# Shared PSUM banks handed out in rotation, expert products paired two tiles to a bank, and the projection, statistics and row-start work moved within the unit schedule

A Trainium2 kernel in raw Bass, reviewed for correctness before it was run.

## The reference

~~~python
import numpy as np
import jax
import jax.numpy as jnp
def _softmax(x, axis=-1):
    return jax.nn.softmax(x, axis=axis)
def _gelu(x):
    return jax.nn.gelu(x, approximate=True)
def _silu(x):
    return jax.nn.silu(x)
def _sigmoid(x):
    return jax.nn.sigmoid(x)
def _layernorm(x, axis=-1, eps=1e-05):
    m = jnp.mean(x, axis=axis, keepdims=True)
    v = jnp.var(x, axis=axis, keepdims=True)
    return (x - m) / jnp.sqrt(v + eps)
def _scatter_add(tgt, idx, src, axis=0):
    return tgt.at[idx].add(src)
def _segment_sum(src, seg, n):
    return jax.ops.segment_sum(src, seg, n)
kernel_name = 'mk_prb_d1_jaxref_r4_1e84d6'
def setup_inputs(seed: int=0):
    np.random.seed(seed)
    _w = jnp.asarray
    def _L0_attn_setup():
        import jax, jax.numpy as jnp
        import numpy as np
        N_HEADS = 16
        HEAD_DIM = 64
        ROPE_THETA = 10000.0
        EPS = 1e-06
        def _rmsnorm(x, w):
            rms = jnp.sqrt(jnp.mean(jnp.square(x), axis=-1, keepdims=True) + EPS)
            return x / rms * w
        def _rope(x, cos, sin):
            x1, x2 = jnp.split(x, 2, axis=-1)
            return jnp.concatenate([x1 * cos - x2 * sin, x1 * sin + x2 * cos], axis=-1)
        key = jax.random.key(seed)
        ks = jax.random.split(key, 3)
        B, T, C = (2, 512, 256)
        x = jax.random.normal(ks[0], (B, T, C), dtype=jnp.float32)
        wqkv = jax.random.normal(ks[1], (3 * N_HEADS * HEAD_DIM, C), dtype=jnp.float32) * C ** (-0.5)
        wo = jax.random.normal(ks[2], (C, N_HEADS * HEAD_DIM), dtype=jnp.float32) * (N_HEADS * HEAD_DIM) ** (-0.5)
        q_norm_w = jnp.ones((HEAD_DIM,), dtype=jnp.float32)
        k_norm_w = jnp.ones((HEAD_DIM,), dtype=jnp.float32)
        return {'x': x, 'wqkv': wqkv, 'wo': wo, 'q_norm_w': q_norm_w, 'k_norm_w': k_norm_w}
    _L0_attn_in = _L0_attn_setup()
    def _L0_ffn_setup():
        import jax, jax.numpy as jnp
        import numpy as np
        B, S, H, E = (2, 2048, 256, 8)
        SCALE = 0.5
        key = jax.random.key(seed)
        k1, k2 = jax.random.split(key)
        x = jax.random.normal(k1, (B, S, H), dtype=jnp.float32)
        gate_w = jax.random.normal(k2, (E, H), dtype=jnp.float32) * 0.02
        coeff = SCALE * (1.0 + 0.05 * jnp.arange(E, dtype=jnp.float32))
        expert_w = coeff[:, None, None] * jnp.eye(H, dtype=jnp.float32)
        return {'x': x, 'gate_w': gate_w, 'expert_w': expert_w}
    _L0_ffn_in = _L0_ffn_setup()
    _d = {'L0_attn_x': _L0_attn_in['x'], 'L0_attn_wqkv': _L0_attn_in['wqkv'], 'L0_attn_wo': _L0_attn_in['wo'], 'L0_attn_q_norm_w': _L0_attn_in['q_norm_w'], 'L0_attn_k_norm_w': _L0_attn_in['k_norm_w'], 'L0_ffn_gate_w': _L0_ffn_in['gate_w'], 'L0_ffn_expert_w': _L0_ffn_in['expert_w']}
    _x0 = _d['L0_attn_x']
    _d['L0_attn_x'] = jax.random.normal(jax.random.fold_in(jax.random.key(seed), 1), (16, 512, 256), dtype=_x0.dtype)
    del _x0
    return _d
def reference(L0_attn_x, L0_attn_wqkv, L0_attn_wo, L0_attn_q_norm_w, L0_attn_k_norm_w, L0_ffn_gate_w, L0_ffn_expert_w):
    def _L0_attn_ref(x, wqkv, wo, q_norm_w, k_norm_w):
        import jax, jax.numpy as jnp
        import numpy as np
        N_HEADS = 16
        HEAD_DIM = 64
        ROPE_THETA = 10000.0
        EPS = 1e-06
        def _rmsnorm(x, w):
            rms = jnp.sqrt(jnp.mean(jnp.square(x), axis=-1, keepdims=True) + EPS)
            return x / rms * w
        def _rope(x, cos, sin):
            x1, x2 = jnp.split(x, 2, axis=-1)
            return jnp.concatenate([x1 * cos - x2 * sin, x1 * sin + x2 * cos], axis=-1)
        B, T, C = x.shape
        H, D = (N_HEADS, HEAD_DIM)
        qkv = jnp.einsum('btc,oc->bto', x, wqkv)
        q, k, v = jnp.split(qkv, 3, axis=-1)
        def to_heads(t):
            return t.reshape(B, T, H, D).transpose(0, 2, 1, 3)
        q, k, v = (to_heads(q), to_heads(k), to_heads(v))
        q = _rmsnorm(q, q_norm_w)
        k = _rmsnorm(k, k_norm_w)
        inv_freq = 1.0 / ROPE_THETA ** (jnp.arange(0, D, 2, dtype=jnp.float32) / D)
        freqs = jnp.arange(T, dtype=jnp.float32)[:, None] * inv_freq
        cos, sin = (jnp.cos(freqs), jnp.sin(freqs))
        q = _rope(q, cos, sin)
        k = _rope(k, cos, sin)
        scale = D ** (-0.5)
        attn = jnp.einsum('bhtd,bhsd->bhts', q, k) * scale
        causal = jnp.tril(jnp.ones((T, T), dtype=bool))
        attn = jnp.where(causal, attn, -jnp.inf)
        attn = jax.nn.softmax(attn.astype(jnp.float32), axis=-1).astype(q.dtype)
        out = jnp.einsum('bhts,bhsd->bhtd', attn, v)
        out = out.transpose(0, 2, 1, 3).reshape(B, T, H * D)
        return jnp.einsum('bte,ce->btc', out, wo)
    def _L0_ffn_ref(x, gate_w, expert_w):
        import jax, jax.numpy as jnp
        import numpy as np
        B, S, H, E = (2, 2048, 256, 8)
        SCALE = 0.5
        scores = jnp.einsum('bsh,eh->bse', x, gate_w)
        chosen = jnp.argmax(scores, axis=-1)
        onehot = jax.nn.one_hot(chosen, gate_w.shape[0], dtype=x.dtype)
        expert_out = jnp.einsum('bsh,efh->bsef', x, expert_w)
        return x + jnp.einsum('bsef,bse->bsf', expert_out, onehot)
    x = L0_attn_x
    xn = _layernorm(x, axis=-1)
    x = x + _L0_attn_ref(xn, L0_attn_wqkv, L0_attn_wo, L0_attn_q_norm_w, L0_attn_k_norm_w) + _L0_ffn_ref(xn, L0_ffn_gate_w, L0_ffn_expert_w)
    return x
_drawn_inputs = setup_inputs
def setup_inputs(seed=0):
    import zlib
    import numpy as np
    out = dict(_drawn_inputs(seed))
    spreads = {'L0_attn_q_norm_w': (1.0, 0.6), 'L0_attn_k_norm_w': (1.0, 0.6)}
    factors = {}
    for name, (base, spread) in spreads.items():
        noise = np.random.default_rng([zlib.crc32(name.encode()), seed]).standard_normal(out[name].shape)
        drawn = base * np.exp(spread * noise) if base else spread * noise
        out[name] = jnp.asarray(drawn.astype(out[name].dtype))
    for name, factor in factors.items():
        out[name] = (out[name] * factor).astype(out[name].dtype)
    return out
~~~

## The kernel before

This version passed the check below.

~~~python
from contextlib import ExitStack
import numpy as np
import concourse.bass as bass
from concourse import mybir
from concourse.alu_op_type import AluOpType as ALU
ACT = mybir.ActivationFunctionType
AX = mybir.AxisListType
F32 = mybir.dt.float32
F32R = mybir.dt.float32r
BF16 = mybir.dt.bfloat16
U32 = mybir.dt.uint32
P = 128
HEADS = 16
D = 64
HEADS_OF_PAIR = 2
PAIRS = HEADS // HEADS_OF_PAIR
SCALE = D ** -0.5
RMS_EPS = 1e-6
LN_EPS = 1e-5
MASKED = -1e30
TERMS = ((0, 0), (0, 1), (1, 0))
ITEMS = (1, 3, 2, 0)
QKV_BANKS = (0, 1, 2, 0)
INV_BANK = 1
EXPERT_BANKS = (2, 0, 1, 2)
KT_BANK, QT_BANK, PROJ_BANK = 0, 1, 2
XT_BANKS = (0, 1)
KT_BANK_XT, QT_BANK_XT, PROJ_BANK_XT = 2, 0, 1
STATS_PAIR = 5
XT_PAIR = 6
START_PAIR = 7
class Seen:
    def __init__(self, eng):
        self.eng, self.n = eng, {}
    def __call__(self, sem, by=1):
        self.n[sem] = self.n.get(sem, 0) + by
        return self.n[sem]
def block_program(nc, x, wqkv_t, wo_t, norm_w, rope_cos, rope_sin, expert_t, out):
    B, T, C = x.shape
    NT = T // P
    NC = C // P
    E = expert_t.shape[2]
    PW = 2 * D
    U = B * PAIRS
    assert PW == P and E == PAIRS and C == 2 * P and T == 512
    x_rows = x.rearrange("b (t p) c -> b p t c", p=P)
    out_rows = out.rearrange("b (t p) c -> b p t c", p=P)
    with ExitStack() as ctx:
        def sb(name, shape, dt=F32):
            return ctx.enter_context(nc.sbuf_tensor(name, shape, dt))
        def sem(name):
            return ctx.enter_context(nc.semaphore(name))
        w_qkv = sb("w_qkv", [P, 2, NC, E + PAIRS * 3 * PW], F32R)
        w_exp = sb("w_exp", [P, 2, NC, E, C], F32R)
        w_out = sb("w_out", [P, 2, PAIRS, C], F32R)
        t_cos = sb("t_cos", [P, NT, 2, D])
        t_sin = sb("t_sin", [P, NT, 2, D])
        nw = sb("nw", [P, 2, D])
        ident = sb("ident", [P, P])
        ident_b = sb("ident_b", [P, P], BF16)
        mask_b = sb("mask_b", [P, P], BF16)
        expert_no = sb("expert_no", [P, E])
        expert_no_i = sb("expert_no_i", [P, E], mybir.dt.int32)
        neg_half = sb("neg_half", [P, 2, 4])
        xin = sb("xin", [P, NT, C])
        xn = sb("xn", [P, NT, C])
        acc = sb("acc", [P, 2, NT, C])
        xn_t = sb("xn_t", [P, 2, 2, NC, T], F32R)
        ln_stat = sb("ln_stat", [P, NT, 6])
        ln_mv = sb("ln_mv", [P, NT, 2])
        ln_ve = sb("ln_ve", [P, NT])
        ln_rstd = sb("ln_rstd", [P, NT])
        top = sb("top", [P, NT, 8])
        top_i = sb("top_i", [P, NT, 8], U32)
        chosen = sb("chosen", [P, NT])
        onehot = sb("onehot", [P, NT, E])
        scores_g = sb("scores_g", [P, NT, E])
        qk_cos = sb("qk_cos", [P, 2, 2 * PW])
        qk_sin = sb("qk_sin", [P, 2, 2 * PW])
        qk_rot = sb("qk_rot", [P, NT, 2 * PW])
        qk_sq = sb("qk_sq", [P, 2, 4, D + 1])
        ss = sb("ss", [P, NT, 4])
        rms_inv = sb("rms_inv", [P, NT, 4])
        v = sb("v", [P, 3, NT, PW])
        q_t = sb("q_t", [P, 2, T], F32R)
        k_t = sb("k_t", [P, 2, T], F32R)
        prob = sb("prob", [P, 2, 2, T])
        prob_t = sb("prob_t", [P, 2, NT, T])
        neg_max = sb("neg_max", [P, NT, 2])
        row_sum = sb("row_sum", [P, 2, NT, 2])
        sum_inv = sb("sum_inv", [P, NT, 2])
        row_inv = sb("row_inv", [P, NT, 2, D])
        inv_t = sb("inv_t", [P, T])
        o_n = sb("o_n", [P, T])
        o_t = sb("o_t", [P, 2, 4, T], F32R)
        ps_g = [ctx.enter_context(nc.psum_tensor(f"ps_g{i}", [P, 512], F32)) for i in range(3)]
        ps_s = ctx.enter_context(nc.psum_tensor("ps_s", [P, 2, 512], F32))
        ps_p = ctx.enter_context(nc.psum_tensor("ps_p", [P, 2, 512], F32))
        ps_o = ctx.enter_context(nc.psum_tensor("ps_o", [P, 512], F32))
        s_consts_dve = sem("s_consts_dve")
        s_iota_dve = sem("s_iota_dve")
        s_pool_self = sem("s_pool_self")
        s_dve_self = sem("s_dve_self")
        s_masks_pe = sem("s_masks_pe")
        s_weights_pe = sem("s_weights_pe")
        w_loaded = [sem(f"w_loaded{i}") for i in range(2)]
        s_w_free = sem("s_w_free")
        s_x_loaded = sem("s_x_loaded")
        s_x_free = sem("s_x_free")
        s_var_pool = sem("s_var_pool")
        s_rstd_dve = sem("s_rstd_dve")
        s_xn_pe = sem("s_xn_pe")
        s_xt = sem("s_xt")
        s_xt_hi = sem("s_xt_hi")
        s_xt_lo = sem("s_xt_lo")
        s_gate = sem("s_gate")
        s_qkv = sem("s_qkv")
        s_sums = sem("s_sums")
        s_v = sem("s_v")
        s_products = sem("s_products")
        s_rot = sem("s_rot")
        s_scaled = sem("s_scaled")
        s_qk_t = sem("s_qk_t")
        s_qk_hi = sem("s_qk_hi")
        s_qk_lo = sem("s_qk_lo")
        s_scores = sem("s_scores")
        s_max = sem("s_max")
        s_prob = sem("s_prob")
        s_pt = sem("s_pt")
        s_prob_t = sem("s_prob_t")
        s_inv = sem("s_inv")
        s_inv_ps = sem("s_inv_ps")
        s_inv_t = sem("s_inv_t")
        s_o = sem("s_o")
        s_o_n = sem("s_o_n")
        s_o_hi = sem("s_o_hi")
        s_o_lo = sem("s_o_lo")
        s_expert = sem("s_expert")
        s_expert_added = sem("s_expert_added")
        s_proj = sem("s_proj")
        s_proj_added = sem("s_proj_added")
        s_out_stored = sem("s_out_stored")
        block = ctx.enter_context(nc.Block())
        units = range(-1, U + 3)
        def live(u):
            return 0 <= u < U
        def pair_of(u):
            return u % PAIRS
        def batch_of(u):
            return u // PAIRS
        def gate_cols(u):
            return E if pair_of(u) == 0 else 0
        def tile(t):
            return slice(t * P, (t + 1) * P)
        def width(k):
            return (ITEMS[k] + 1) * P
        def turns_x(u):
            return pair_of(u) == XT_PAIR and 0 <= batch_of(u) and batch_of(u) + 1 < B
        def qk_banks(u):
            return (KT_BANK_XT, QT_BANK_XT) if turns_x(u) else (KT_BANK, QT_BANK)
        def projection(u):
            if not 3 <= u < U + 3:
                return None
            group, half = divmod(u - 3, 2)
            return group, half, PROJ_BANK_XT if turns_x(u) else PROJ_BANK
        chunk = 2 * P * NT * 2
        staged = prob_t[:, :, :, :].rearrange("p a t n -> p (a t n)")
        def weight_chunks():
            cols = PAIRS * 3 * PW // 2
            for c in range(NC):
                for at, n in ((0, E + cols), (E + cols, cols)):
                    yield w_qkv[:, :, c, at:at + n], wqkv_t[:, c, at:at + n]
            for c in range(NC):
                yield (w_exp[:, :, c, :, :].rearrange("p a e n -> p a (e n)"),
                       expert_t[:, c, :, :].rearrange("p e n -> p (e n)"))
            yield (w_out[:, :, :, :].rearrange("p a h n -> p a (h n)"), wo_t.rearrange("p h n -> p (h n)"))
        @block.sync
        def _(sp):
            for dst, src in ((xin[:, :, :], x_rows[0]), (nw[:, :, :], norm_w), (t_cos[:, :, 0, :], rope_cos),
                             (t_sin[:, :, 0, :], rope_sin)):
                sp.dma_start(dst, src).then_inc(s_consts_dve, 16)
            for n, (dst, src) in enumerate(weight_chunks()):
                if n >= 2:
                    sp.wait_ge(s_w_free, n - 1)
                at = (n % 2) * chunk
                sp.dma_start(staged[:, at:at + src.free_size()], src).then_inc(w_loaded[n % 2], 16)
            for b in range(B + 1):
                if 0 < b:
                    for half in range(2):
                        rows = slice(2 * half, 2 * half + 2)
                        sp.wait_ge(s_proj_added, PAIRS * (b - 1) + PAIRS - 1 + half)
                        sp.dma_start(out_rows[b - 1][:, rows, :], acc[:, (b - 1) % 2, rows, :]).then_inc(s_out_stored, 16)
                if b + 1 < B:
                    sp.wait_ge(s_x_free, b + 1)
                    sp.dma_start(xin[:, :, :], x_rows[b + 1]).then_inc(s_x_loaded, 16)
            sp.wait_ge(s_out_stored, 16 * 2 * B)
        @block.gpsimd
        def _(pool):
            seen = Seen(pool)
            pool.memset(ident[:, :], 0.0)
            pool.memset(ident_b[:, :], 0.0)
            pool.memset(mask_b[:, :], 0.0)
            pool.memset(neg_half[:, :, :], -0.5)
            pool.memset(qk_sq[:, :, :, D:D + 1], D * RMS_EPS)
            pool.iota(expert_no_i[:, :], [[1, E]], base=0, channel_multiplier=0).then_inc(s_pool_self, 1)
            pool.wait_ge(s_pool_self, seen(s_pool_self))
            for m in (ident, ident_b):
                pool.affine_select(out=m[:, :], in_=m[:, :], compare_op=ALU.not_equal, fill=1.0,
                                   base=0, pattern=[[-1, P]], channel_multiplier=1)
            pool.affine_select(out=mask_b[:, :], in_=mask_b[:, :], compare_op=ALU.is_ge, fill=MASKED,
                               base=0, pattern=[[-1, P]], channel_multiplier=1).then_inc(s_masks_pe, 1)
            pool.tensor_copy(expert_no[:, :], expert_no_i[:, :]).then_inc(s_iota_dve, 1)
            def row_deviations(b):
                pool.wait_ge(s_var_pool, b + 1)
                pool.tensor_tensor(ln_rstd[:, :], ln_ve[:, :], neg_half[:, 0, :], ALU.pow).then_inc(s_rstd_dve, 1)
            def rotate(u, t):
                cos, sin, rot = [y.rearrange("p (h two d) -> p h two d", two=2, d=D // 2)
                                 for y in (qk_cos[:, t % 2, :], qk_sin[:, t % 2, :], qk_rot[:, t, :])]
                pool.wait_ge(s_products, NT * u + t + 1)
                for a in range(2):
                    r = pool.tensor_tensor(rot[:, :, a, :], cos[:, :, a, :], sin[:, :, 1 - a, :], ALU.add)
                r.then_inc(s_rot, 1)
            def scale(u, ts):
                pool.wait_ge(s_sums, NT * u + ts[-1] + 1)
                pool.tensor_tensor(rms_inv[:, ts[0]:ts[-1] + 1, :], ss[:, ts[0]:ts[-1] + 1, :], neg_half[:, :, :],
                                   ALU.pow).then_inc(s_pool_self, 1)
                pool.wait_ge(s_pool_self, seen(s_pool_self))
                for t in ts:
                    rot = qk_rot[:, t, :].rearrange("p (n d) -> p n d", d=D)
                    r = pool.tensor_tensor(rot, rot, rms_inv[:, t, :].unsqueeze(2).to_broadcast([P, 4, D]), ALU.mult)
                return r
            def unit(u):
                if live(u + 1):
                    if u >= 0:
                        pool.wait_ge(s_qk_t, 2 * (u + 1))
                    rotate(u + 1, 0)
                    rotate(u + 1, 1)
                    scale(u + 1, (0, 1))
                    rotate(u + 1, 2)
                    rotate(u + 1, 3)
                    scale(u + 1, (2, 3)).then_inc(s_scaled, 1)
                if live(u) and pair_of(u) == STATS_PAIR and batch_of(u) + 1 < B:
                    row_deviations(batch_of(u) + 1)
            row_deviations(0)
            for u in units:
                unit(u)
        @block.scalar
        def _(act):
            def take_xt(b):
                for c in range(NC):
                    act.wait_ge(s_xt, NC * b + c + 1)
                    act.activation(xn_t[:, b % 2, 0, c, :], ps_g[XT_BANKS[c]][:, :], ACT.Copy).then_inc(s_xt_hi, 1)
            def take_qkv(u, t):
                gate = gate_cols(u)
                ps = ps_g[QKV_BANKS[t]][:, gate:]
                n = NT * u + t
                act.wait_ge(s_qkv, n + 1)
                if n >= 2:
                    act.wait_ge(s_sums, n - 1)
                act.activation(qk_sq[:, t % 2, :, 0:D], ps[:, 0:2 * PW].rearrange("p (n d) -> p n d", d=D), ACT.Square)
                if gate:
                    act.activation(scores_g[:, t, :], ps_g[QKV_BANKS[t]][:, 0:E], ACT.Copy).then_inc(s_gate, 1)
                act.activation(v[:, u % 3, t, :], ps[:, 2 * PW:3 * PW], ACT.Copy).then_inc(s_v, 1)
            def take_qk(u):
                for n, (dst, i) in enumerate(zip((k_t, q_t), qk_banks(u - 1))):
                    act.wait_ge(s_qk_t, 2 * u + n + 1)
                    act.activation(dst[:, 0, :], ps_g[i][:, :], ACT.Copy).then_inc(s_qk_hi, 1)
            def softmax(u, k):
                i, w, n = ITEMS[k], width(k), NT * u + k
                act.wait_ge(s_max, n + 1)
                for h in range(HEADS_OF_PAIR):
                    r = act.activation(prob[:, n % 2, h, 0:w], ps_s[:, h, 0:w], ACT.Exp, bias=neg_max[:, i, h:h + 1],
                                       scale=1.0, accum_out=row_sum[:, u % 2, i, h:h + 1])
                    r.then_inc(s_prob, 1)
            def take_pt(u, k):
                i, w = ITEMS[k], width(k)
                act.wait_ge(s_pt, NT * u + k + 1)
                act.activation(prob_t[:, :, 0:i + 1, tile(i)], ps_p[:, :, 0:w].rearrange("p h (j q) -> p h j q", q=P),
                               ACT.Copy).then_inc(s_prob_t, 1)
            def take_inverse(u):
                act.wait_ge(s_inv_ps, u + 1)
                if u >= 1:
                    act.wait_ge(s_o_n, u)
                act.activation(inv_t[:, :], ps_g[INV_BANK][:, :], ACT.Copy).then_inc(s_inv_t, 1)
            def take_o(u):
                act.wait_ge(s_o_n, u + 1)
                act.activation(o_t[:, 0, u % 4, :], o_n[:, :], ACT.Copy).then_inc(s_o_hi, 1)
            def unit(u):
                if live(u - 1):
                    take_pt(u - 1, 3)
                if live(u):
                    softmax(u, 0)
                if live(u + 1):
                    take_qkv(u + 1, 0)
                    take_qkv(u + 1, 1)
                    take_qkv(u + 1, 2)
                if live(u):
                    softmax(u, 1)
                    take_pt(u, 0)
                if live(u + 1):
                    take_qkv(u + 1, 3)
                if live(u - 1):
                    take_inverse(u - 1)
                if live(u):
                    softmax(u, 2)
                    take_pt(u, 1)
                if live(u - 1):
                    take_o(u - 1)
                if live(u):
                    softmax(u, 3)
                    take_pt(u, 2)
                if turns_x(u):
                    take_xt(batch_of(u) + 1)
                if live(u + 1):
                    take_qk(u + 1)
            take_xt(0)
            for u in units:
                unit(u)
        @block.tensor
        def _(pe):
            until = [(), (), ()]
            def bank(i, *released):
                for sem, n in until[i]:
                    pe.wait_ge(sem, n)
                until[i] = released
                return ps_g[i]
            def product(ps, lhs, rhs, parts):
                for c in parts:
                    for a, b in TERMS:
                        r = pe.matmul(ps, lhs(a, c), rhs(b, c), start=(c == parts[0] and (a, b) == TERMS[0]),
                                      stop=(c == parts[-1] and (a, b) == TERMS[-1]))
                return r
            def transpose_xn(b):
                pe.wait_ge(s_xn_pe, b + 1)
                for c in range(NC):
                    ps = bank(XT_BANKS[c], (s_xt_lo, NC * b + c + 1))
                    for t in range(NT):
                        r = pe.transpose(ps[:, tile(t)], xn[:, t, tile(c)], ident[:, :])
                    r.then_inc(s_xt, 1)
            def qkv(u, t):
                b, gate = batch_of(u), gate_cols(u)
                at = E - gate + pair_of(u) * 3 * PW
                if pair_of(u) == 0 and t == 0:
                    pe.wait_ge(s_xt_lo, NC * (b + 1))
                n = NT * u + t
                product(bank(QKV_BANKS[t], (s_products, n + 1))[:, 0:gate + 3 * PW], lambda a, c: xn_t[:, b % 2, a, c, tile(t)],
                        lambda w, c: w_qkv[:, w, c, at:at + gate + 3 * PW], range(NC)).then_inc(s_qkv, 1)
            def expert(u, t):
                b = batch_of(u)
                product(bank(EXPERT_BANKS[t], (s_expert_added, NT * u + t + 1))[:, 0:C], lambda a, c: xn_t[:, b % 2, a, c, tile(t)],
                        lambda w, c: w_exp[:, w, c, pair_of(u), :], range(NC)).then_inc(s_expert, 1)
            def project(u):
                group, half, i = projection(u)
                pe.wait_ge(s_o_lo, 2 * group + 2)
                ps = bank(i, (s_proj_added, u - 2))
                for t in (2 * half, 2 * half + 1):
                    r = product(ps[:, (t % 2) * C:(t % 2 + 1) * C], lambda a, n: o_t[:, a, (2 * group + n) % 4, tile(t)],
                                lambda w, n: w_out[:, w, pair_of(2 * group + n), :], range(2))
                r.then_inc(s_proj, 1)
            def transpose_qk(u):
                pe.wait_ge(s_scaled, u + 1)
                for n, i in enumerate(qk_banks(u - 1)):
                    ps = bank(i, (s_qk_lo, 2 * u + n + 1))
                    for t in range(NT):
                        r = pe.transpose(ps[:, tile(t)], qk_rot[:, t, tile(1 - n)], ident[:, :])
                    r.then_inc(s_qk_t, 1)
            def scores(u, k):
                i, w, n = ITEMS[k], width(k), NT * u + k
                if k == 0:
                    pe.wait_ge(s_qk_lo, 2 * (u + 1))
                if n >= 1:
                    pe.wait_ge(s_prob, 2 * n)
                for m, (a, b) in enumerate(TERMS):
                    for h in range(HEADS_OF_PAIR):
                        rows = slice(h * D, (h + 1) * D)
                        pe.matmul(ps_s[:, h, 0:w], q_t[rows, a, tile(i)], k_t[rows, b, 0:w],
                                  start=(m == 0), stop=(m == 2))
                for h in range(HEADS_OF_PAIR):
                    r = pe.matmul(ps_s[:, h, tile(i)], ident_b[:, :], mask_b[:, :], start=False, stop=True,
                                  skip_group_check=True)
                r.then_inc(s_scores, 1)
            def transpose_probs(u, k):
                n = NT * u + k
                pe.wait_ge(s_prob, 2 * (n + 1))
                if n >= 1:
                    pe.wait_ge(s_prob_t, n)
                for h in range(HEADS_OF_PAIR):
                    for j in range(ITEMS[k] + 1):
                        r = pe.transpose(ps_p[:, h, tile(j)], prob[:, n % 2, h, tile(j)], ident[:, :])
                r.then_inc(s_pt, 1)
            def values(u):
                pe.wait_ge(s_prob_t, NT * (u + 1))
                if u >= 1:
                    pe.wait_ge(s_o_n, u)
                for j in range(NT):
                    for h in range(HEADS_OF_PAIR):
                        rows = slice(h * D, (h + 1) * D)
                        r = pe.matmul(ps_o[rows, j * P:], v[:, u % 3, j, rows], prob_t[:, h, j, j * P:],
                                      start=(j == 0), stop=(j == NT - 1), skip_group_check=True)
                r.then_inc(s_o, 1)
            def transpose_inverse(u):
                pe.wait_ge(s_inv, u + 1)
                ps = bank(INV_BANK, (s_inv_t, u + 1))
                for i in range(NT):
                    r = pe.transpose(ps[:, tile(i)], row_inv[:, i, :, :].rearrange("p h d -> p (h d)"),
                                     ident[:, :])
                r.then_inc(s_inv_ps, 1)
            def unit(u):
                if live(u):
                    scores(u, 0)
                if live(u - 1):
                    transpose_probs(u - 1, 3)
                if live(u + 1):
                    qkv(u + 1, 0)
                    qkv(u + 1, 1)
                    qkv(u + 1, 2)
                if live(u):
                    scores(u, 1)
                if live(u - 1):
                    values(u - 1)
                if live(u):
                    transpose_probs(u, 0)
                if live(u + 1):
                    qkv(u + 1, 3)
                if live(u - 1):
                    transpose_inverse(u - 1)
                if live(u):
                    scores(u, 2)
                    transpose_probs(u, 1)
                    expert(u, 0)
                    expert(u, 1)
                    expert(u, 2)
                if live(u):
                    scores(u, 3)
                    transpose_probs(u, 2)
                if turns_x(u):
                    expert(u, 3)
                    transpose_xn(batch_of(u) + 1)
                if live(u + 1):
                    transpose_qk(u + 1)
                if live(u) and not turns_x(u):
                    expert(u, 3)
                if projection(u):
                    project(u)
            pe.wait_ge(s_masks_pe, 1)
            transpose_xn(0)
            pe.wait_ge(s_weights_pe, 1)
            for u in units:
                unit(u)
        @block.vector
        def _(dve):
            seen = Seen(dve)
            def own(r):
                r.then_inc(s_dve_self, 1)
                dve.wait_ge(s_dve_self, seen(s_dve_self))
            def row_stats(b):
                if b >= 1:
                    dve.wait_ge(s_x_loaded, 16 * b)
                for t in range(NT):
                    r = dve.bn_stats(ln_stat[:, t, :], xin[:, t, :])
                own(r)
                for t in range(NT):
                    r = dve.bn_aggr(ln_mv[:, t, :], ln_stat[:, t, :])
                own(r)
                dve.tensor_scalar(ln_ve[:, :], ln_mv[:, :, 1], LN_EPS, None, ALU.add).then_inc(s_var_pool, 1)
            def normalise_x(b):
                dve.wait_ge(s_rstd_dve, b + 1)
                for t in range(NT):
                    r = dve.tensor_scalar(xn[:, t, :], xin[:, t, :], ln_mv[:, t, 0:1], ln_rstd[:, t:t + 1],
                                          ALU.subtract, ALU.mult)
                r.then_inc(s_xn_pe, 1)
            def take_xt(b):
                for c in range(NC):
                    dve.wait_ge(s_xt_hi, NC * b + c + 1)
                    dve.tensor_tensor(xn_t[:, b % 2, 1, c, :], ps_g[XT_BANKS[c]][:, :],
                                      xn_t[:, b % 2, 0, c, :].bitcast(F32), ALU.subtract).then_inc(s_xt_lo, 1)
            def start_rows(b):
                if b >= 2:
                    dve.wait_ge(s_out_stored, 16 * 2 * (b - 1))
                dve.tensor_tensor(acc[:, b % 2, :, :], xin[:, :, :], xn[:, :, :], ALU.add).then_inc(s_x_free, 1)
            def choose(b):
                dve.wait_ge(s_gate, NT * (b + 1))
                for t in range(NT):
                    r = dve.max(top[:, t, :], scores_g[:, t, :])
                own(r)
                for t in range(NT):
                    r = dve.max_index(top_i[:, t, :], top[:, t, :], scores_g[:, t, :])
                own(r)
                own(dve.tensor_copy(chosen[:, :], top_i[:, :, 0]))
                for t in range(NT):
                    r = dve.tensor_scalar(onehot[:, t, :], expert_no[:, :], chosen[:, t:t + 1], None, ALU.is_equal)
                own(r)
            def rope_products(u, t):
                n, gate = NT * u + t, gate_cols(u)
                dve.wait_ge(s_v, n + 1)
                if n >= 2:
                    dve.wait_ge(s_rot, n - 1)
                src = ps_g[QKV_BANKS[t]][:, gate:gate + 2 * PW].rearrange("p (n h d) -> p n h d", n=2, h=2)
                for dst, table in ((qk_cos, t_cos), (qk_sin, t_sin)):
                    r = dve.tensor_tensor(dst[:, t % 2, :].rearrange("p (n h d) -> p n h d", n=2, h=2), src,
                                          table[:, t, :, :].unsqueeze(2).to_broadcast([P, 2, 2, D]), ALU.mult)
                r.then_inc(s_products, 1)
                dve.tensor_reduce(ss[:, t, :], qk_sq[:, t % 2, :, :], AX.X, ALU.add).then_inc(s_sums, 1)
            def take_qk(u):
                for n, (dst, i) in enumerate(zip((k_t, q_t), qk_banks(u - 1))):
                    dve.wait_ge(s_qk_hi, 2 * u + n + 1)
                    dve.tensor_tensor(dst[:, 1, :], ps_g[i][:, :], dst[:, 0, :].bitcast(F32), ALU.subtract)\
                        .then_inc(s_qk_lo, 1)
            def row_max(u, k):
                i, w = ITEMS[k], width(k)
                dve.wait_ge(s_scores, NT * u + k + 1)
                dve.tensor_reduce(neg_max[:, i, :], ps_s[:, :, 0:w], AX.X, ALU.max, negate=True).then_inc(s_max, 1)
            def invert_sums(u):
                dve.wait_ge(s_prob, 2 * NT * (u + 1))
                own(dve.reciprocal(sum_inv[:, :, :], row_sum[:, u % 2, :, :]))
                dve.tensor_copy(row_inv[:, :, :, :], sum_inv[:, :, :].unsqueeze(3).to_broadcast([P, NT, 2, D]))\
                    .then_inc(s_inv, 1)
            def normalise_o(u):
                dve.wait_ge(s_inv_t, u + 1)
                dve.wait_ge(s_o, u + 1)
                dve.tensor_tensor(o_n[:, :], ps_o[:, :], inv_t[:, :], ALU.mult).then_inc(s_o_n, 1)
            def take_o(u):
                dve.wait_ge(s_o_hi, u + 1)
                dve.tensor_tensor(o_t[:, 1, u % 4, :], o_n[:, :], o_t[:, 0, u % 4, :].bitcast(F32), ALU.subtract)\
                    .then_inc(s_o_lo, 1)
            def take_expert(u, t):
                b = batch_of(u)
                dve.wait_ge(s_expert, NT * u + t + 1)
                dve.scalar_tensor_tensor(acc[:, b % 2, t, :], ps_g[EXPERT_BANKS[t]][:, 0:C],
                                         onehot[:, t, pair_of(u):pair_of(u) + 1], acc[:, b % 2, t, :], ALU.mult, ALU.add)\
                    .then_inc(s_expert_added, 1)
            def take_projection(u):
                group, half, i = projection(u)
                b = batch_of(2 * group)
                rows = slice(2 * half, 2 * half + 2)
                dve.wait_ge(s_proj, u - 2)
                dve.tensor_tensor(acc[:, b % 2, rows, :], ps_g[i][:, :].rearrange("p (t c) -> p t c", c=C),
                                  acc[:, b % 2, rows, :], ALU.add).then_inc(s_proj_added, 1)
            def unit(u):
                if live(u):
                    row_max(u, 0)
                if live(u - 1):
                    invert_sums(u - 1)
                if live(u + 1):
                    rope_products(u + 1, 0)
                    rope_products(u + 1, 1)
                    rope_products(u + 1, 2)
                if live(u):
                    row_max(u, 1)
                if live(u + 1):
                    rope_products(u + 1, 3)
                if live(u):
                    row_max(u, 2)
                if live(u - 1):
                    normalise_o(u - 1)
                if live(u):
                    take_expert(u, 0)
                    take_expert(u, 1)
                    if pair_of(u) == STATS_PAIR and batch_of(u) + 1 < B:
                        row_stats(batch_of(u) + 1)
                    if turns_x(u):
                        normalise_x(batch_of(u) + 1)
                    take_expert(u, 2)
                    row_max(u, 3)
                if live(u - 1):
                    take_o(u - 1)
                if turns_x(u):
                    take_expert(u, 3)
                    take_xt(batch_of(u) + 1)
                if live(u + 1):
                    take_qk(u + 1)
                if live(u) and not turns_x(u):
                    take_expert(u, 3)
                if pair_of(u) == START_PAIR and batch_of(u) + 1 < B:
                    start_rows(batch_of(u) + 1)
                    choose(batch_of(u) + 1)
                if projection(u):
                    take_projection(u)
            dve.wait_ge(s_consts_dve, 64)
            row_stats(0)
            normalise_x(0)
            own(dve.tensor_scalar(nw[:, 0, :], nw[:, 0, :], SCALE * D, None, ALU.mult))
            for table in (t_cos, t_sin):
                own(dve.tensor_copy(table[:, :, 1, :], table[:, :, 0, :]))
                for t in range(NT):
                    dve.tensor_tensor(table[:, t, :, :], table[:, t, :, :], nw[:, :, :], ALU.mult)
            for n, (dst, src) in enumerate(weight_chunks()):
                dve.wait_ge(w_loaded[n % 2], 16 * (n // 2 + 1))
                w = staged[:, (n % 2) * chunk:(n % 2) * chunk + src.free_size()]
                own(dve.tensor_copy(dst[:, 0, :], w))
                dve.tensor_tensor(dst[:, 1, :], w, dst[:, 0, :].bitcast(F32), ALU.subtract).then_inc(s_w_free, 1)
            dve.drain().then_inc(s_weights_pe, 1)
            dve.wait_ge(s_iota_dve, 1)
            take_xt(0)
            for u in units:
                unit(u)
def rope_tables(T, half):
    f = np.float32
    expo = (np.arange(0, 2 * half, 2, dtype=f) / f(2 * half)).astype(np.float64)
    inv = (1.0 / (10000.0 ** expo).astype(f).astype(np.float64)).astype(f)
    ang = (np.arange(T, dtype=f)[:, None] * inv).astype(np.float64)
    return np.cos(ang).astype(f), np.sin(ang).astype(f)
def kernel(**inputs):
    import concourse.bacc as bacc
    from concourse.bass_utils import run_bass_kernel_spmd
    x = np.ascontiguousarray(inputs["L0_attn_x"])
    B, T, C = x.shape
    nt, ncp = T // P, C // P
    wqkv = np.asarray(inputs["L0_attn_wqkv"])
    wqkv_t = wqkv.reshape(3, PAIRS, 2 * D, ncp, P).transpose(4, 3, 1, 0, 2).reshape(P, ncp, PAIRS * 6 * D)
    wo_t = np.asarray(inputs["L0_attn_wo"]).reshape(C, PAIRS, 2 * D).transpose(2, 1, 0)
    gate_w = np.asarray(inputs["L0_ffn_gate_w"])
    gate_t = gate_w.reshape(-1, ncp, P).transpose(2, 1, 0)
    wqkv_t = np.concatenate([gate_t, wqkv_t], axis=2)
    expert_t = np.asarray(inputs["L0_ffn_expert_w"]).reshape(-1, C, ncp, P).transpose(3, 2, 0, 1)
    norm_w = np.stack([np.asarray(inputs["L0_attn_q_norm_w"]), np.asarray(inputs["L0_attn_k_norm_w"])])
    norm_w = np.broadcast_to(norm_w, (P, 2, D))
    cos, sin = rope_tables(T, D // 2)
    rope_cos = np.concatenate([cos, cos], 1).reshape(nt, P, D).transpose(1, 0, 2)
    rope_sin = np.concatenate([sin, -sin], 1).reshape(nt, P, D).transpose(1, 0, 2)
    arrays = {
        "x": x, "wqkv_t": wqkv_t, "wo_t": wo_t, "norm_w": norm_w, "rope_cos": rope_cos, "rope_sin": rope_sin,
        "expert_t": expert_t,
    }
    arrays = {f"in_{k}": np.ascontiguousarray(a) for k, a in arrays.items()}
    nc = bacc.Bacc("TRN2", target_bir_lowering=False, num_devices=1)
    args = [nc.dram_tensor(k, a.shape, mybir.dt.from_np(a.dtype), kind="ExternalInput").ap() for k, a in arrays.items()]
    args.append(nc.dram_tensor("out", x.shape, F32, kind="ExternalOutput").ap())
    block_program(nc, *args)
    r = run_bass_kernel_spmd(nc, [arrays], core_ids=[0])
    return r.results[0]["out"]
~~~

## The change

The three shared PSUM banks are now handed out round-robin in the order of `USES`, with `g_bank` giving every engine the same bank number, instead of from fixed per-use tables. Two expert tiles share one 512-column bank, so an expert costs two bank turns per unit rather than four. Projection moves into the middle of the unit, the second expert pair is drained at the head of the next unit, and layer-norm statistics, normalisation and row start move earlier. The aim is that the tensor engine waits less often for a bank to be released.

~~~diff
--- before.py
+++ after.py
@@ -19,15 +19,11 @@
 LN_EPS = 1e-5
 MASKED = -1e30
 TERMS = ((0, 0), (0, 1), (1, 0))
 ITEMS = (1, 3, 2, 0)
-QKV_BANKS = (0, 1, 2, 0)
-INV_BANK = 1
-EXPERT_BANKS = (2, 0, 1, 2)
-KT_BANK, QT_BANK, PROJ_BANK = 0, 1, 2
-XT_BANKS = (0, 1)
-KT_BANK_XT, QT_BANK_XT, PROJ_BANK_XT = 2, 0, 1
-STATS_PAIR = 5
+USES = ("qkv0", "qkv1", "qkv2", "qkv3", "inv", "proj", "experts0", "xt0", "xt1", "kt", "qt", "experts1")
+STATS_PAIR = 4
+NORM_PAIR = 5
 XT_PAIR = 6
 START_PAIR = 7
 class Seen:
     def __init__(self, eng):
@@ -155,15 +151,27 @@
         def width(k):
             return (ITEMS[k] + 1) * P
         def turns_x(u):
             return pair_of(u) == XT_PAIR and 0 <= batch_of(u) and batch_of(u) + 1 < B
-        def qk_banks(u):
-            return (KT_BANK_XT, QT_BANK_XT) if turns_x(u) else (KT_BANK, QT_BANK)
+        def g_bank(u, use):
+            at = 0
+            for n in range(-1, u):
+                at += len(USES) if turns_x(n) else len(USES) - 2
+            uses = USES if turns_x(u) else [n for n in USES if n not in ("xt0", "xt1")]
+            return (at + uses.index(use)) % 3
+        def qkv_bank(u, t):
+            return g_bank(u - 1, f"qkv{t}")
+        def qk_bank(u, n):
+            return g_bank(u - 1, ("kt", "qt")[n])
+        def xt_bank(b, c):
+            return g_bank((b - 1) * PAIRS + XT_PAIR, f"xt{c}") if b else c
+        def expert_bank(u, t):
+            return g_bank(u, f"experts{t // 2}")
         def projection(u):
             if not 3 <= u < U + 3:
                 return None
             group, half = divmod(u - 3, 2)
-            return group, half, PROJ_BANK_XT if turns_x(u) else PROJ_BANK
+            return group, half, g_bank(u, "proj")
         chunk = 2 * P * NT * 2
         staged = prob_t[:, :, :, :].rearrange("p a t n -> p (a t n)")
         def weight_chunks():
             cols = PAIRS * 3 * PW // 2
@@ -248,24 +256,24 @@
         def _(act):
             def take_xt(b):
                 for c in range(NC):
                     act.wait_ge(s_xt, NC * b + c + 1)
-                    act.activation(xn_t[:, b % 2, 0, c, :], ps_g[XT_BANKS[c]][:, :], ACT.Copy).then_inc(s_xt_hi, 1)
+                    act.activation(xn_t[:, b % 2, 0, c, :], ps_g[xt_bank(b, c)][:, :], ACT.Copy).then_inc(s_xt_hi, 1)
             def take_qkv(u, t):
                 gate = gate_cols(u)
-                ps = ps_g[QKV_BANKS[t]][:, gate:]
+                ps = ps_g[qkv_bank(u, t)][:, gate:]
                 n = NT * u + t
                 act.wait_ge(s_qkv, n + 1)
                 if n >= 2:
                     act.wait_ge(s_sums, n - 1)
                 act.activation(qk_sq[:, t % 2, :, 0:D], ps[:, 0:2 * PW].rearrange("p (n d) -> p n d", d=D), ACT.Square)
                 if gate:
-                    act.activation(scores_g[:, t, :], ps_g[QKV_BANKS[t]][:, 0:E], ACT.Copy).then_inc(s_gate, 1)
+                    act.activation(scores_g[:, t, :], ps_g[qkv_bank(u, t)][:, 0:E], ACT.Copy).then_inc(s_gate, 1)
                 act.activation(v[:, u % 3, t, :], ps[:, 2 * PW:3 * PW], ACT.Copy).then_inc(s_v, 1)
             def take_qk(u):
-                for n, (dst, i) in enumerate(zip((k_t, q_t), qk_banks(u - 1))):
+                for n, dst in enumerate((k_t, q_t)):
                     act.wait_ge(s_qk_t, 2 * u + n + 1)
-                    act.activation(dst[:, 0, :], ps_g[i][:, :], ACT.Copy).then_inc(s_qk_hi, 1)
+                    act.activation(dst[:, 0, :], ps_g[qk_bank(u, n)][:, :], ACT.Copy).then_inc(s_qk_hi, 1)
             def softmax(u, k):
                 i, w, n = ITEMS[k], width(k), NT * u + k
                 act.wait_ge(s_max, n + 1)
                 for h in range(HEADS_OF_PAIR):
@@ -280,9 +288,9 @@
             def take_inverse(u):
                 act.wait_ge(s_inv_ps, u + 1)
                 if u >= 1:
                     act.wait_ge(s_o_n, u)
-                act.activation(inv_t[:, :], ps_g[INV_BANK][:, :], ACT.Copy).then_inc(s_inv_t, 1)
+                act.activation(inv_t[:, :], ps_g[g_bank(u + 1, "inv")][:, :], ACT.Copy).then_inc(s_inv_t, 1)
             def take_o(u):
                 act.wait_ge(s_o_n, u + 1)
                 act.activation(o_t[:, 0, u % 4, :], o_n[:, :], ACT.Copy).then_inc(s_o_hi, 1)
             def unit(u):
@@ -332,9 +340,9 @@
                 return r
             def transpose_xn(b):
                 pe.wait_ge(s_xn_pe, b + 1)
                 for c in range(NC):
-                    ps = bank(XT_BANKS[c], (s_xt_lo, NC * b + c + 1))
+                    ps = bank(xt_bank(b, c), (s_xt_lo, NC * b + c + 1))
                     for t in range(NT):
                         r = pe.transpose(ps[:, tile(t)], xn[:, t, tile(c)], ident[:, :])
                     r.then_inc(s_xt, 1)
             def qkv(u, t):
@@ -342,14 +350,17 @@
                 at = E - gate + pair_of(u) * 3 * PW
                 if pair_of(u) == 0 and t == 0:
                     pe.wait_ge(s_xt_lo, NC * (b + 1))
                 n = NT * u + t
-                product(bank(QKV_BANKS[t], (s_products, n + 1))[:, 0:gate + 3 * PW], lambda a, c: xn_t[:, b % 2, a, c, tile(t)],
+                product(bank(qkv_bank(u, t), (s_products, n + 1))[:, 0:gate + 3 * PW], lambda a, c: xn_t[:, b % 2, a, c, tile(t)],
                         lambda w, c: w_qkv[:, w, c, at:at + gate + 3 * PW], range(NC)).then_inc(s_qkv, 1)
-            def expert(u, t):
+            def experts(u, ts):
                 b = batch_of(u)
-                product(bank(EXPERT_BANKS[t], (s_expert_added, NT * u + t + 1))[:, 0:C], lambda a, c: xn_t[:, b % 2, a, c, tile(t)],
-                        lambda w, c: w_exp[:, w, c, pair_of(u), :], range(NC)).then_inc(s_expert, 1)
+                ps = bank(expert_bank(u, ts[0]), (s_expert_added, NT * u + ts[-1] + 1))
+                for t in ts:
+                    r = product(ps[:, (t % 2) * C:(t % 2 + 1) * C], lambda a, c: xn_t[:, b % 2, a, c, tile(t)],
+                                lambda w, c: w_exp[:, w, c, pair_of(u), :], range(NC))
+                r.then_inc(s_expert, 1)
             def project(u):
                 group, half, i = projection(u)
                 pe.wait_ge(s_o_lo, 2 * group + 2)
                 ps = bank(i, (s_proj_added, u - 2))
@@ -358,10 +369,10 @@
                                 lambda w, n: w_out[:, w, pair_of(2 * group + n), :], range(2))
                 r.then_inc(s_proj, 1)
             def transpose_qk(u):
                 pe.wait_ge(s_scaled, u + 1)
-                for n, i in enumerate(qk_banks(u - 1)):
-                    ps = bank(i, (s_qk_lo, 2 * u + n + 1))
+                for n in range(2):
+                    ps = bank(qk_bank(u, n), (s_qk_lo, 2 * u + n + 1))
                     for t in range(NT):
                         r = pe.transpose(ps[:, tile(t)], qk_rot[:, t, tile(1 - n)], ident[:, :])
                     r.then_inc(s_qk_t, 1)
             def scores(u, k):
@@ -399,9 +410,9 @@
                                       start=(j == 0), stop=(j == NT - 1), skip_group_check=True)
                 r.then_inc(s_o, 1)
             def transpose_inverse(u):
                 pe.wait_ge(s_inv, u + 1)
-                ps = bank(INV_BANK, (s_inv_t, u + 1))
+                ps = bank(g_bank(u + 1, "inv"), (s_inv_t, u + 1))
                 for i in range(NT):
                     r = pe.transpose(ps[:, tile(i)], row_inv[:, i, :, :].rearrange("p h d -> p (h d)"),
                                      ident[:, :])
                 r.then_inc(s_inv_ps, 1)
@@ -426,23 +437,21 @@
                     transpose_inverse(u - 1)
                 if live(u):
                     scores(u, 2)
                     transpose_probs(u, 1)
-                    expert(u, 0)
-                    expert(u, 1)
-                    expert(u, 2)
+                if projection(u):
+                    project(u)
+                if live(u):
+                    experts(u, (0, 1))
                 if live(u):
                     scores(u, 3)
                     transpose_probs(u, 2)
                 if turns_x(u):
-                    expert(u, 3)
                     transpose_xn(batch_of(u) + 1)
                 if live(u + 1):
                     transpose_qk(u + 1)
-                if live(u) and not turns_x(u):
-                    expert(u, 3)
-                if projection(u):
-                    project(u)
+                if live(u):
+                    experts(u, (2, 3))
             pe.wait_ge(s_masks_pe, 1)
             transpose_xn(0)
             pe.wait_ge(s_weights_pe, 1)
             for u in units:
@@ -471,9 +480,9 @@
                 r.then_inc(s_xn_pe, 1)
             def take_xt(b):
                 for c in range(NC):
                     dve.wait_ge(s_xt_hi, NC * b + c + 1)
-                    dve.tensor_tensor(xn_t[:, b % 2, 1, c, :], ps_g[XT_BANKS[c]][:, :],
+                    dve.tensor_tensor(xn_t[:, b % 2, 1, c, :], ps_g[xt_bank(b, c)][:, :],
                                       xn_t[:, b % 2, 0, c, :].bitcast(F32), ALU.subtract).then_inc(s_xt_lo, 1)
             def start_rows(b):
                 if b >= 2:
                     dve.wait_ge(s_out_stored, 16 * 2 * (b - 1))
@@ -494,18 +503,18 @@
                 n, gate = NT * u + t, gate_cols(u)
                 dve.wait_ge(s_v, n + 1)
                 if n >= 2:
                     dve.wait_ge(s_rot, n - 1)
-                src = ps_g[QKV_BANKS[t]][:, gate:gate + 2 * PW].rearrange("p (n h d) -> p n h d", n=2, h=2)
+                src = ps_g[qkv_bank(u, t)][:, gate:gate + 2 * PW].rearrange("p (n h d) -> p n h d", n=2, h=2)
                 for dst, table in ((qk_cos, t_cos), (qk_sin, t_sin)):
                     r = dve.tensor_tensor(dst[:, t % 2, :].rearrange("p (n h d) -> p n h d", n=2, h=2), src,
                                           table[:, t, :, :].unsqueeze(2).to_broadcast([P, 2, 2, D]), ALU.mult)
                 r.then_inc(s_products, 1)
                 dve.tensor_reduce(ss[:, t, :], qk_sq[:, t % 2, :, :], AX.X, ALU.add).then_inc(s_sums, 1)
             def take_qk(u):
-                for n, (dst, i) in enumerate(zip((k_t, q_t), qk_banks(u - 1))):
+                for n, dst in enumerate((k_t, q_t)):
                     dve.wait_ge(s_qk_hi, 2 * u + n + 1)
-                    dve.tensor_tensor(dst[:, 1, :], ps_g[i][:, :], dst[:, 0, :].bitcast(F32), ALU.subtract)\
+                    dve.tensor_tensor(dst[:, 1, :], ps_g[qk_bank(u, n)][:, :], dst[:, 0, :].bitcast(F32), ALU.subtract)\
                         .then_inc(s_qk_lo, 1)
             def row_max(u, k):
                 i, w = ITEMS[k], width(k)
                 dve.wait_ge(s_scores, NT * u + k + 1)
@@ -522,14 +531,15 @@
             def take_o(u):
                 dve.wait_ge(s_o_hi, u + 1)
                 dve.tensor_tensor(o_t[:, 1, u % 4, :], o_n[:, :], o_t[:, 0, u % 4, :].bitcast(F32), ALU.subtract)\
                     .then_inc(s_o_lo, 1)
-            def take_expert(u, t):
+            def take_experts(u, ts):
                 b = batch_of(u)
-                dve.wait_ge(s_expert, NT * u + t + 1)
-                dve.scalar_tensor_tensor(acc[:, b % 2, t, :], ps_g[EXPERT_BANKS[t]][:, 0:C],
-                                         onehot[:, t, pair_of(u):pair_of(u) + 1], acc[:, b % 2, t, :], ALU.mult, ALU.add)\
-                    .then_inc(s_expert_added, 1)
+                dve.wait_ge(s_expert, 2 * u + ts[0] // 2 + 1)
+                for t in ts:
+                    dve.scalar_tensor_tensor(acc[:, b % 2, t, :], ps_g[expert_bank(u, t)][:, (t % 2) * C:(t % 2 + 1) * C],
+                                             onehot[:, t, pair_of(u):pair_of(u) + 1], acc[:, b % 2, t, :],
+                                             ALU.mult, ALU.add).then_inc(s_expert_added, 1)
             def take_projection(u):
                 group, half, i = projection(u)
                 b = batch_of(2 * group)
                 rows = slice(2 * half, 2 * half + 2)
@@ -539,9 +549,12 @@
             def unit(u):
                 if live(u):
                     row_max(u, 0)
                 if live(u - 1):
+                    take_experts(u - 1, (2, 3))
                     invert_sums(u - 1)
+                if pair_of(u) == START_PAIR and batch_of(u) + 1 < B:
+                    start_rows(batch_of(u) + 1)
                 if live(u + 1):
                     rope_products(u + 1, 0)
                     rope_products(u + 1, 1)
                     rope_products(u + 1, 2)
@@ -552,31 +565,27 @@
                 if live(u):
                     row_max(u, 2)
                 if live(u - 1):
                     normalise_o(u - 1)
-                if live(u):
-                    take_expert(u, 0)
-                    take_expert(u, 1)
-                    if pair_of(u) == STATS_PAIR and batch_of(u) + 1 < B:
+                if projection(u):
+                    take_projection(u)
+                if live(u) and batch_of(u) + 1 < B:
+                    if pair_of(u) == STATS_PAIR:
                         row_stats(batch_of(u) + 1)
-                    if turns_x(u):
+                    if pair_of(u) == NORM_PAIR:
                         normalise_x(batch_of(u) + 1)
-                    take_expert(u, 2)
+                if live(u):
+                    take_experts(u, (0, 1))
+                if live(u):
                     row_max(u, 3)
                 if live(u - 1):
                     take_o(u - 1)
                 if turns_x(u):
-                    take_expert(u, 3)
                     take_xt(batch_of(u) + 1)
                 if live(u + 1):
                     take_qk(u + 1)
-                if live(u) and not turns_x(u):
-                    take_expert(u, 3)
                 if pair_of(u) == START_PAIR and batch_of(u) + 1 < B:
-                    start_rows(batch_of(u) + 1)
                     choose(batch_of(u) + 1)
-                if projection(u):
-                    take_projection(u)
             dve.wait_ge(s_consts_dve, 64)
             row_stats(0)
             normalise_x(0)
             own(dve.tensor_scalar(nw[:, 0, :], nw[:, 0, :], SCALE * D, None, ALU.mult))
~~~

## The check

The check is the build for the chip, then a run in the instruction-level simulator with its race detector on. The run must end, and the outputs must be finite and agree with the reference within bounds. The ways it can end:

A. it passes
B. a data race: two accesses to the same memory (SBUF, PSUM or DRAM) that nothing orders, a PSUM bank conflict among them
C. a semaphore race: a wait that different increments can meet, or an increment or clear that is not ordered with a wait and can change what the wait sees
D. deadlock or hang: instructions wait on each other for ever, whether the build finds the cycle, the simulator stops, or the run times out
E. NaN or inf turns up in an output or on the way
F. wrong values: finite, but they differ from the reference by more than the check allows
G. a read of memory that was never written or still holds another tile's data, or an access out of bounds
H. the build refuses the kernel: no space, an operand or instruction that the hardware rules do not allow, or a check of the builder such as low-precision accumulation
I. the chip stops the program with an error

## The review, before the run

**Bank rotation.** The PE order in a unit is qkv0–2, qkv3, inverse, project, experts 0/1, (xn transposes), kt, qt, experts 2/3, which is exactly `USES`. An ordinary unit advances 10 uses and a `turns_x` unit 12. Readers use the same function with matching offsets: `g_bank(u - 1, …)` for qkv and kt/qt, `g_bank(u + 1, "inv")` for the inverse. PE still passes through `bank()`, which waits on the real last user, so skipped uses at both ends are harmless.

**Deadlock.** Each bank waits on the use three places back.
- qkv2(u+2) waits for `take_experts(u, (2, 3))`. DVE reaches that after `row_max(u+1, 0)`, whose scores PE has already issued.
- kt waits for the inverse and qt for `take_projection(u)`, both earlier on ACT and DVE.
- In a `turns_x` unit, kt waits for experts 0/1, qt for xt0, and experts 2/3 for xt1.
- `project(5)` needs `s_o_lo` of 4, supplied in DVE unit 4.

No cycle found.

**Counts.** `s_expert` rises 2 per unit; the waits are 2u+1 and 2u+2. `s_expert_added` rises 4 per unit; the releases are 4u+2 and 4u+4. `s_proj_added` still reads u-2. The last expert pair (unit 127) is taken in unit 128, before the store.

**Two groups in a bank.** The second `start` clears written-bits, not data, and the first group is already closed. Safe.

**Other buffers.**
- `o_t` slot reuse is ordered by `take_projection` preceding the next `normalise_o`.
- `xin` for batch 2 is requested after DVE unit 10 and read in unit 12.
- `xn` written in unit 5 is read by PE in unit 6 and by `start_rows` in unit 7.
- `start_rows` in unit 15 waits for batch 0's stores, issued around unit 10.

**`acc` on DVE: least trusted.** `take_projection(u)` now runs just before `take_experts(u, (0, 1))`. At u=3, `projection` gives group 0, half 0, so it writes `acc[:, 0, 0:2, :]`. The next DVE work waits for `s_expert >= 7` and reads and rewrites `acc[:, 0, 0, :]`, then row 1.

That wait proves only that PE finished `experts(3, (0, 1))`. Its bank was released by `s_products` of qkv3. PE does not look at `s_proj_added` until the qt bank, which is later. No `own` stands between the two DVE instructions, so nothing orders this read after write. The same happens at pairs 5 and 7, and at pairs 3, 5 and 7 of later batches.

The Trainium skill's VectorE page says that the drain between DVE instructions does not make a same-engine read-after-write safe without a semaphore. The rest of the kernel respects this: `row_stats`, `choose`, `invert_sums` and Pool's `scale` all wait on their own increments.

The old version was ordered too. `expert(u, 3)` and `project(u)` both used bank 2, so PE waited for `s_expert_added` before projecting. In `turns_x` units kt on bank 2 did the same. The new schedule drops that ordering.

The other `acc` pairs hold. `take_experts(u-1, (2, 3))` is followed by the `own` in `invert_sums`. `take_experts(u, (0, 1))` is ordered through PE before `experts(u, (2, 3))` and its wait. `start_rows` is followed by the `own` calls in `choose`.

**`onehot`: a second fault, in values.** It is one buffer, `[P, NT, E]`. At the end of unit 7, `choose(1)` overwrites it. In unit 8, `take_experts(7, (2, 3))` still belongs to batch 0 and reads `onehot[:, 2:4, 7]`, now batch 1's choices. The accesses are program-ordered and separated by `own`, so this is not a race.

Half the tokens of batches 0–14 get expert 7's term by the wrong mask. About 2·(1/8)(7/8) = 22% of those are off by 0.675·xn. That would fail the comparison if the run reached it.

**Shapes and build.** Expert slices are 256 columns inside a 512-column bank. PSUM still uses 8 banks, and each DVE instruction has one PSUM input. Nothing new is read unwritten.

The choice is between the unit-3 hazard stopping the run and the final comparison failing. The detector acts first if it checks DVE against itself, which the pervasive `own` calls suggest.

A 2%, B 60%, C 1%, D 2%, E 0.5%, F 32%, G 1%, H 1%, I 0.5%

Forecast: B

## The result

The version failed with a data race.

~~~text
RaceCondition: Single-core race (core 0)
READ(acc) without proper synchronization with prior op WRITE(acc) which is DVE instruction #161, but this READ is only synchronized with DVE instructions through #157.
Prior Instruction I-29988 : DVE TensorTensor wait:S[s_proj]>=1 out=[dt.float32@acc_set:[[2048, 128], [1, 512]]] in=[dt.float32@ps_g0_set:[[512, 128], [1, 512]], dt.float32@acc_set:[[2048, 128], [1, 512]]] op=AluOpType.add  update:S[s_proj_added]++1
Current Instruction I-29990 : DVE TensorScalarPtr wait:S[s_expert]>=7 out=[dt.float32@acc_set:[[2048, 128], [1, 256]]] in=[dt.float32@ps_g1_set:[[512, 128], [1, 256]], dt.float32@onehot_set+3:[[32, 128], [1, 1]], dt.float32@acc_set:[[2048, 128], [1, 256]]] op0=AluOpType.mult reverse0=False op1=AluOpType.add reverse1=False apply_transpose=False is_tensor_scalar_addr=False is_scalar_tensor_tensor=True is_tensor_tensor_scan=False negate_second_output=False  update:S[s_expert_added]++1
~~~

## The repair

A later version passed the same check. Against the failing version:

~~~diff
--- before.py
+++ after.py
@@ -535,6 +535,8 @@
             def take_experts(u, ts):
                 b = batch_of(u)
                 dve.wait_ge(s_expert, 2 * u + ts[0] // 2 + 1)
+                if projection(u):
+                    dve.wait_ge(s_proj_added, u - 2)
                 for t in ts:
                     dve.scalar_tensor_tensor(acc[:, b % 2, t, :], ps_g[expert_bank(u, t)][:, (t % 2) * C:(t % 2 + 1) * C],
                                              onehot[:, t, pair_of(u):pair_of(u) + 1], acc[:, b % 2, t, :],
@@ -564,10 +566,12 @@
                     rope_products(u + 1, 3)
                 if live(u):
                     row_max(u, 2)
-                if live(u - 1):
-                    normalise_o(u - 1)
+                    if pair_of(u) == 0:
+                        choose(batch_of(u))
                 if projection(u):
                     take_projection(u)
+                if live(u - 1):
+                    normalise_o(u - 1)
                 if live(u) and batch_of(u) + 1 < B:
                     if pair_of(u) == STATS_PAIR:
                         row_stats(batch_of(u) + 1)
@@ -583,8 +587,6 @@
                     take_xt(batch_of(u) + 1)
                 if live(u + 1):
                     take_qk(u + 1)
-                if pair_of(u) == START_PAIR and batch_of(u) + 1 < B:
-                    choose(batch_of(u) + 1)
             dve.wait_ge(s_consts_dve, 64)
             row_stats(0)
             normalise_x(0)
~~~

## Which parts matter

Each of these was run through the same check:

- only the part of the repair at lines 538 to 538 (from `for t in ts:`) of the failing version: gave wrong values ("output 0 (16, 512, 256): relative error 7.999e-02 (under 2e-2 is asked for); farthest at (9, 476, 119): 15.551702499389648 for 12.157026290893555")
- only the part of the repair at lines 567 to 570 (from `if live(u - 1):`) of the failing version: failed with a data race, as before
- only the part of the repair at lines 586 to 587 (from `if pair_of(u) == START_PAIR and batch_of(u) + 1 < B:`) of the failing version: read memory that it had not written, or went out of bounds ("RuntimeError: Attempt to read data for sbuf tensor onehot (id: 29) accessed memory that's uninitialized")
- the repair without its part at lines 538 to 538 (from `for t in ts:`) of the failing version: failed with a data race, as before
- the repair without its part at lines 567 to 570 (from `if live(u - 1):`) of the failing version: read memory that it had not written, or went out of bounds ("RuntimeError: Attempt to read data for sbuf tensor onehot (id: 29) accessed memory that's uninitialized")
- the repair without its part at lines 586 to 587 (from `if pair_of(u) == START_PAIR and batch_of(u) + 1 < B:`) of the failing version: gave wrong values ("output 0 (16, 512, 256): relative error 7.999e-02 (under 2e-2 is asked for); farthest at (9, 476, 119): 15.551702499389648 for 12.157026290893555")

## Why

The reported race is on `acc`, between two consecutive DVE steps of unit 3.

The prior instruction waits for `s_proj` at 1. `take_projection` waits for `u - 2`, so u = 3. `projection(3)` gives group 0, half 0, so it writes `acc[:, 0, 0:2, :]`.

The current instruction waits for `s_expert` at 7. `take_experts` waits for `2 * u + ts[0] // 2 + 1`, which is 7 for u = 3 and ts = (0, 1). It reads and rewrites `acc[:, 0, 0, :]`. The banks agree: `g_bank(3, "proj")` is (40 + 5) % 3 = 0 and the expert bank is 46 % 3 = 1, matching `ps_g0` and `ps_g1`.

Between the two, DVE never waits on a count that shows the projection add has completed. The `s_expert` wait shows that PE finished `experts(3, (0, 1))`. For its bank, PE had waited only on the previous user of bank 1, use 43, which is qkv3 of unit 4. That use is released by `s_products` at 20.

Counting DVE instructions from the release gives the tool's numbers: the last product of `rope_products(4, 3)`, its reduce, `row_max(3, 2)`, `normalise_o(2)`, then `take_projection(3)`. That is #157 through #161, so "only synchronized with DVE instructions through #157" is exactly that release. PE waits on `s_proj_added` only at the qt bank, later in the unit.

Before the change, `take_projection` closed the unit, and the `own` in the next unit's `invert_sums` came before the next expert add.

**The part that removes the race** is the wait at line 538, `dve.wait_ge(s_proj_added, u - 2)`. `take_projection(u)` makes increment number u - 2, so the wait is met only when that add has completed. It is a real ordering. For `take_experts(u - 1, (2, 3))` it asks for an older count. With this part alone the race is gone; the repair without it fails with a data race.

**A second fault** then shows: relative error 7.999e-02. `onehot` is a single buffer, and the change moved `take_experts(u - 1, (2, 3))` to the next unit. `choose(batch_of(u) + 1)` still ran at the end of pair 7, so expert 7 of tiles 2 and 3 used the next batch's mask.

Row 476 of batch 9 lies in tile 3, as this predicts. About 10% of tokens would gain or lose 0.675·xn, which by a rough estimate gives an error near 8%.

The parts at 567–570 and 586–587 cure this together. They move `choose` into pair 0 of the new batch, after the old batch's last `onehot` read and before the new batch's first. Adding the new call while keeping the old one leaves the same 7.999e-02. Removing the old call without adding the new one reads `onehot` uninitialised. With both of these parts and without line 538 the run still failed with a data race.

The part at 567–570 also swaps `take_projection` and `normalise_o`. The run with line 538 alone kept the old order and met no race and no hang, so nothing shown needs the swap. The full repair without the swap was not run.

## On a chip

The Trainium skill's VectorE page says that the drain between DVE instructions does not make a same-engine read-after-write safe, so the `acc` hazard is real in kind; but its measured copy case is stale in the writer's tail, and one intervening DVE op removed it, while here the first reader takes the first half of the written columns, so harm for this pair is not shown. The `onehot` fault follows from program order in the code and would give wrong results on a chip too.

## The review in hindsight

The forecast was right, and the fault was named at the exact unit and wait: "That wait proves only that PE finished `experts(3, (0, 1))`. Its bank was released by `s_products` of qkv3." Following the PE wait back to the release it rests on decided it, and the tool's #157 is that release.

The `onehot` fault was also found in advance, with its place and size, and the run with line 538 alone confirmed it. Ranking it second held, since the race stopped the run in unit 3.

One step was true of the old code but covered the other direction: "The old version was ordered too. `expert(u, 3)` and `project(u)` both used bank 2, so PE waited for `s_expert_added` before projecting." That orders expert adds before the projection. The pair that broke is projection before expert adds. In the old code that pair was ordered because `take_projection` ended the unit and `own` in `invert_sums` stood before the next `take_expert`.

## What to carry to other kernels

When a read-modify-write of a shared accumulator is moved next to another one on the same engine, find the wait that shows the first has completed. A wait on another engine's semaphore shows this engine's own completions only as far as the releases that engine had waited for, directly or through a third engine, so trace it back to a numbered instruction. When a consumer is moved into the next trip, check every single-copy table it reads, since the producer for the next batch may already have overwritten it. After fixing a race, compare values again, because the race can stop the run before a second fault shows.
